# A change to a kernel

A Trainium2 kernel in Tile. Each change is traced through the code before it is run; then its result is given, and at the end why.

## The inputs

From the reference program:

~~~python
kernel_name = 'mk_conv_preact_d2_conv_nhwc96_29db72'
~~~

The reference program's inputs, by name, type and shape:

~~~text
x: float32 [1, 64, 64, 96]
L0_conv_in_proj_w: float32 [96, 384]
L0_conv_conv_w: float32 [192, 1, 3, 3]
L0_conv_conv_b: float32 [192]
L0_conv_x_proj_w: float32 [192, 38]
L0_conv_dt_proj_w: float32 [6, 192]
L0_conv_dt_proj_b: float32 [192]
L0_conv_A_log: float32 [192, 16]
L0_conv_D_skip: float32 [192]
L0_conv_out_proj_w: float32 [192, 96]
L0_conv_ln_g: float32 [192]
L0_conv_ln_b: float32 [192]
L1_conv_W_in: float32 [384, 96]
L1_conv_conv_w: float32 [192, 3]
L1_conv_conv_b: float32 [192]
L1_conv_W_x: float32 [38, 192]
L1_conv_W_dt: float32 [192, 6]
L1_conv_b_dt: float32 [192]
L1_conv_A_log: float32 [192, 16]
L1_conv_D: float32 [192]
L1_conv_W_out: float32 [96, 192]
~~~

## The kernel

This version passes the check below. Lines that stand in the diff are not repeated here, as marked.

~~~python
from contextlib import ExitStack
import numpy as np
import concourse.bass as bass
import concourse.tile as tile
from concourse import mybir
from concourse._compat import with_exitstack
from concourse.masks import make_identity
F32 = mybir.dt.float32
AF = mybir.ActivationFunctionType
ALU = mybir.AluOpType
PSUM = bass.MemoryType.PSUM
DRAM = bass.MemoryType.DRAM
H = W = 64
L = H * W
C = 96
DI = 192
NS = 16
R = 6
E = R + 2 * NS
P = 128
HALF = DI - P
GRP = 3
NB = 512
NCH = L // NB
CH = 1024
NSC = L // CH
GN_EPS = 1e-5
LN_EPS = 1e-5
UNITS = ([(n,) for n in range(NS)], [(n, n + NS // 2) for n in range(NS // 2)])
A_COL = (0, NS)
CB, DTB, DSK, LNG, LNB, ALOG = 0, 2, 4, 6, 8, 10
NVEC = ALOG + NS + NS // 2
def _log1p_coefficients(degree=9):
    cheb, poly = np.polynomial.chebyshev, np.polynomial.polynomial
    nodes = np.cos((np.arange(degree + 1) + 0.5) * np.pi / (degree + 1))
    at = (nodes + 1) / 2
    in_x = cheb.cheb2poly(cheb.chebfit(nodes, np.log1p(at) / at, degree))
    out = np.zeros(1)
    for a in in_x[::-1]:
# ... lines 40 to 45 stand in the diff
def group_norm_scale(nc, sb, ps, grp, stats, name):
    mv = sb.tile([C, 2], F32, name=f"mv_{name}")
    nc.vector.bn_aggr(mv, stats)
    mean, dev, rstd = (sb.tile([C, 1], F32, name=f"{x}_{name}") for x in ("mean", "dev", "rstd"))
    p0 = ps.tile([C, 1], F32, tag="gn", name=f"gn0_{name}")
    nc.tensor.matmul(p0, grp, mv[:, 0:1], start=True, stop=True)
    nc.vector.tensor_scalar(mean, p0, 1.0 / GRP, None, ALU.mult)
    nc.vector.tensor_sub(dev, mv[:, 0:1], mean)
    nc.vector.scalar_tensor_tensor(dev, dev, dev, mv[:, 1:2], ALU.mult, ALU.add)
    p1 = ps.tile([C, 1], F32, tag="gn", name=f"gn1_{name}")
    nc.tensor.matmul(p1, grp, dev, start=True, stop=True)
    nc.vector.tensor_scalar(rstd, p1, 1.0 / GRP, GN_EPS, ALU.mult, ALU.add)
    nc.scalar.activation(rstd, rstd, AF.Sqrt)
    nc.vector.reciprocal(rstd, rstd)
    return mean, rstd
def load_layer(nc, sb, vec, w_z, w_x, dt_w, w_out, name):
    lay = {}
    lay["vec"] = sb.tile([P, NVEC], F32, name=f"vec_{name}")
    nc.sync.dma_start(lay["vec"], vec)
    lay["A"] = sb.tile([P, NVEC - ALOG], F32, name=f"A_{name}")
    nc.scalar.activation(lay["A"], lay["vec"][:, ALOG:], AF.Exp)
    nc.vector.tensor_scalar(lay["A"], lay["A"], -1.0, None, ALU.mult)
    lay["w_z"] = sb.tile([C, 2, P], F32, name=f"wz_{name}")
    nc.scalar.dma_start(lay["w_z"], w_z)
    lay["dt_w"] = sb.tile([R, 2, P], F32, name=f"dtw_{name}")
    nc.scalar.dma_start(lay["dt_w"], dt_w)
    for key, src, n in (("w_x", w_x, E), ("w_out", w_out, C)):
        lay[key] = [
            sb.tile([P, n], F32, name=f"{key}0_{name}"),
            sb.tile([HALF, n], F32, name=f"{key}1_{name}"),
        ]
        nc.sync.dma_start(lay[key][0], src[0:P])
        nc.sync.dma_start(lay[key][1], src[P:DI])
    return lay
def over_inner(nc, out, w, rhs0, rhs1):
    nc.tensor.matmul(out, w[0], rhs0, start=True, stop=False)
    nc.tensor.matmul(out, w[1], rhs1, start=False, stop=True)
def conv_in(nc, lay, u, sb, ps, w_in, conv_w, taps, shifted, dbl, name):
    wi = sb.tile([C, 2 * P], F32, name=f"wi_{name}")
    nc.sync.dma_start(wi, w_in)
    cw = sb.tile([C, taps, 2 * P], F32, name=f"cw_{name}")
    nc.scalar.dma_start(
        cw.rearrange("p k d -> p (k d)"),
        conv_w.rearrange("o k d -> o (k d)").to_broadcast([C, taps * 2 * P]),
    )
    for k in range(taps):
        nc.vector.tensor_mul(cw[:, k, :], cw[:, k, :], wi)
    for c in range(NCH):
        col = bass.ts(c, NB)
        for t in range(2):
            pc = ps.tile([P, NB], F32, tag="conv", bufs=3, name=f"pc_{name}_{c}_{t}")
            for k in range(taps):
                nc.tensor.matmul(
                    pc, cw[:, k, t * P : (t + 1) * P], shifted(c, k),
                    start=(k == 0), stop=(k == taps - 1),
                )
            nc.scalar.activation(
                u[:, t, col], pc, AF.Silu, bias=lay["vec"][:, CB + t : CB + t + 1]
            )
        pd = ps.tile([E, NB], F32, tag="dbl", bufs=2, name=f"pd_{name}_{c}")
        over_inner(nc, pd, lay["w_x"], u[:, 0, col], u[0:HALF, 1, col])
        nc.vector.tensor_copy(dbl[:, col], pd)
def make_dt(nc, tc, lay, t, dt, dbl_dram, name):
    bias = lay["vec"][:, DTB + t : DTB + t + 1]
    with tc.tile_pool(name=f"dt_{name}", bufs=2) as sb, tc.tile_pool(
        name=f"dtp_{name}", bufs=2, space=PSUM
    ) as ps:
        for c in range(NCH):
            col = bass.ts(c, NB)
            low = sb.tile([R, NB], F32, tag="low", name=f"low_{name}_{c}")
            nc.sync.dma_start(low, dbl_dram[0:R, col])
            pv = ps.tile([P, NB], F32, tag="pv", name=f"pv_{name}_{c}")
            nc.tensor.matmul(pv, lay["dt_w"][:, t, :], low, start=True, stop=True)
            e = sb.tile([P, NB], F32, tag="e", name=f"e_{name}_{c}")
            nc.scalar.activation(e, pv, AF.Abs, bias=bias)
            nc.scalar.activation(e, e, AF.Exp, scale=-1.0)
            nc.vector.tensor_scalar(dt[:, col], pv, bias, 0.0, ALU.add, ALU.max)
            p = sb.tile([P, NB], F32, tag="p", name=f"p_{name}_{c}")
            nc.vector.tensor_scalar(p, e, LOG1P[-1], None, ALU.mult)
            for a in LOG1P[-2::-1]:
                nc.vector.scalar_tensor_tensor(p, p, a, e, ALU.add, ALU.mult)
            nc.vector.tensor_add(dt[:, col], dt[:, col], p)
def load_states(nc, out, dbl_dram, first, states, c):
    share = P // len(states)
    for i, n in enumerate(states):
        row = dbl_dram[first + n : first + n + 1, bass.ts(c, CH)]
        nc.sync.dma_start(out[i * share : (i + 1) * share, :], row.to_broadcast([share, CH]))
def scan_tile(nc, lay, t, dt, w, gates, dbl_dram, fold, gate_bias, y, pools, name):
    units = UNITS[t]
    for ui, states in enumerate(units):
        a = lay["A"][:, A_COL[t] + ui : A_COL[t] + ui + 1]
        tag = f"{name}_{ui}"
        b, cc, da = [], [], []
        for c in range(NSC):
            b.append(pools["B"].tile([P, CH], F32, tag="B", name=f"B_{tag}_{c}"))
            load_states(nc, b[c], dbl_dram, R, states, c)
            cc.append(pools["C"].tile([P, CH], F32, tag="C", name=f"C_{tag}_{c}"))
            load_states(nc, cc[c], dbl_dram, R + NS, states, c)
            da.append(pools["dA"].tile([P, CH], F32, tag="dA", name=f"dA_{tag}_{c}"))
            nc.scalar.activation(da[c], dt[:, bass.ts(c, CH)], AF.Exp, scale=a)
        for gi, (backward, cum) in enumerate(gates):
            start = ui == 0 and gi == 0
            stop = ui == len(units) - 1 and gi == len(gates) - 1
            carry = 0.0
            for c in range(NSC)[:: -1 if backward else 1]:
                col = bass.ts(c, CH)
                if gi == 0:
                    nc.vector.tensor_mul(b[c], b[c], w[:, col])
                if cum is None:
                    f, into = b[c], b[c]
                else:
                    into = pools["g"].tile([P, CH], F32, tag="g", name=f"g_{tag}_{gi}_{c}")
                    nc.scalar.activation(into, cum[:, col], AF.Sigmoid, scale=a, bias=gate_bias)
                    nc.vector.tensor_mul(into, into, b[c])
                    f = into
                h = pools["h"].tile([P, CH], F32, tag="h", name=f"h_{tag}_{gi}_{c}")
                if backward:
                    nc.vector.tensor_tensor_scan(
                        reverse(h), reverse(da[c]), reverse(f), carry, ALU.mult, ALU.add
                    )
                    carry = h[:, 0:1]
                else:
                    nc.vector.tensor_tensor_scan(h, da[c], f, carry, ALU.mult, ALU.add)
                    carry = h[:, CH - 1 : CH]
                nc.vector.tensor_mul(into, h, cc[c])
                for k in range(CH // NB):
                    nc.tensor.matmul(
# ... lines 173 to 218 stand in the diff
            eng.dma_start(
# ... lines 220 to 237 stand in the diff
                pad[:, 1 + c * rows : 1 + (c + 1) * rows, 1 : W + 1],
# ... lines 239 to 247 stand in the diff
        nc.sync.dma_start(dbl_rows, dbl)
        dblc = sb.tile([E, L], F32, name="dblc")
        nc.vector.tensor_copy(
            dblc.rearrange("p (w h) -> p w h", h=H), dbl.rearrange("p (h w) -> p w h", w=W)
        )
        nc.scalar.dma_start(dbl_cols, dblc)
    for t in range(2):
        with tc.tile_pool(name=f"seq{t}", bufs=5) as seq:
            def seq_tile(name):
# ... lines 257 to 281 stand in the diff
                        to.rearrange("p (w h) -> p w h", h=H), of.rearrange("p (h w) -> p w h", w=W)
                    )
# ... lines 284 to 310 stand in the diff
            over_inner(nc, pm, mones, u[:, 0, col], u[0:HALF, 1, col])
            sq = sb.tile([P, 2, NB], F32, tag="sq", name=f"sq_{c}")
            for t in range(2):
                nc.vector.tensor_sub(u[:, t, col], u[:, t, col], pm)
                nc.scalar.activation(sq[:, t, :], u[:, t, col], AF.Square)
# ... lines 316 to 322 stand in the diff
                    u[:, t, col], u[:, t, col], gsc[t], sd, ALU.mult, ALU.mult
                )
        for c in range(NCH):
            col = bass.ts(c, NB)
            xc = sb.tile([C, NB], F32, tag="xc", name=f"xc_{c}")
            nc.sync.dma_start(xc, xT_dram[:, col])
            xn = sb.tile([C, NB], F32, tag="xn", name=f"xn_{c}")
# ... lines 330 to 348 stand in the diff
                pad1[:, 2 + c * NB : 2 + (c + 1) * NB], x1[:, bass.ts(c, NB)],
                mean1, rstd1, ALU.subtract, ALU.mult,
# ... lines 351 to 364 stand in the diff
                pools = {
                    k: st.enter_context(tc.tile_pool(name=f"{k}1_{t}", bufs=n))
                    for k, n in (("B", 6), ("C", 6), ("dA", 6), ("h", 3))
                }
# ... lines 369 to 380 stand in the diff
        for c in range(NCH):
            col = bass.ts(c, NB)
# ... lines 383 to 406 stand in the diff
    columns = [_tiles(v).reshape(2, P).T for v in (conv_b, dt_b, d, g, b)]
    low, high = a_log[P:, : NS // 2], a_log[P:, NS // 2 :]
    return np.concatenate([*columns, a_log[:P], np.concatenate([low, high])], axis=1)
def kernel(**inputs):
    import concourse.bacc as _bacc
    from concourse.bass_utils import run_bass_kernel_spmd as _run
    i = {k: np.asarray(v) for k, v in inputs.items()}
    l0 = {k[len("L0_conv_") :]: v for k, v in i.items() if k.startswith("L0_conv_")}
    l1 = {k[len("L1_conv_") :]: v for k, v in i.items() if k.startswith("L1_conv_")}
    w_in1 = l1["W_in"].T
    none = l1["D"]
    arrays = {
        "x": i["x"].reshape(L, C),
        "w_in0": _tiles(l0["in_proj_w"][:, :DI]),
        "w_z0": _tiles(l0["in_proj_w"][:, DI:]).reshape(C, 2, P),
        "cw0": _tiles(l0["conv_w"].reshape(DI, 9).T)[None],
        "w_x0": l0["x_proj_w"],
        "dt_w0": _tiles(l0["dt_proj_w"]).reshape(R, 2, P),
        "w_out0": l0["out_proj_w"],
        "vec0": _vectors(
            l0["conv_b"], l0["dt_proj_b"], l0["D_skip"], l0["ln_g"], l0["ln_b"], l0["A_log"]
        ),
        "w_in1": _tiles(w_in1[:, :DI]),
        "w_z1": _tiles(w_in1[:, DI:]).reshape(C, 2, P),
        "cw1": _tiles(l1["conv_w"].T)[None],
        "w_x1": l1["W_x"].T,
        "dt_w1": _tiles(l1["W_dt"].T).reshape(R, 2, P),
        "w_out1": l1["W_out"].T,
        "vec1": _vectors(l1["conv_b"], l1["b_dt"], l1["D"], none, none, l1["A_log"]),
    }
    arrays = {k: np.ascontiguousarray(v) for k, v in arrays.items()}
    nc = _bacc.Bacc("TRN2", target_bir_lowering=False, num_devices=1)
    args = [
        nc.dram_tensor(f"in_{k}", v.shape, mybir.dt.from_np(v.dtype), kind="ExternalInput").ap()
        for k, v in arrays.items()
    ]
    args.append(nc.dram_tensor("out_0", (L, C), F32, kind="ExternalOutput").ap())
    with tile.TileContext(nc) as tc:
        tile_kernel(tc, *args)
    r = _run(nc, [{f"in_{k}": v for k, v in arrays.items()}], core_ids=[0])
    return r.results[0]["out_0"].reshape(i["x"].shape)
~~~

## The check

Each version is built for the chip and then run in the instruction-level simulator with its race detector on. The run must end, and the outputs must be finite and agree with the reference within bounds. A version can fail by a data race, a semaphore race, a deadlock, NaN or inf, wrong values, a read of memory that it has not written, or a refusal by the build. The simulator fills memory that was never written with NaN and refuses most reads of bytes that still belong to an earlier tile. Tile gives a tile its slot at its first write; tiles of one tag take their slots in the order in which the code first writes them, while other ready work may be reordered; a deadlock over slots is found when the kernel is built.

## Change 1, to the kernel above

~~~diff
--- before.py
+++ after.py
@@ -40,6 +40,32 @@
         out = poly.polyadd(poly.polymul(out, [-1.0, 2.0]), [a])
     return [float(a) for a in out]
 LOG1P = _log1p_coefficients()
+WCLASS = ((0, 1, 160), (1, 2, 80), (2, 4, 56), (4, 16, 32))
+DIRS = 4
+WT = 192
+WIN = WCLASS[0][2]
+GONE = -105.0
+def _log1p_quadratics(degree=8):
+    cheb, poly = np.polynomial.chebyshev, np.polynomial.polynomial
+    nodes = np.cos((np.arange(degree + 1) + 0.5) * np.pi / (degree + 1))
+    at = (nodes + 1) / 2
+    in_x = cheb.cheb2poly(cheb.chebfit(nodes, np.log1p(at) / at, degree))
+    p = np.zeros(1)
+    for a in in_x[::-1]:
+        p = poly.polyadd(poly.polymul(p, [-1.0, 2.0]), [a])
+    roots = [z for z in poly.polyroots(p) if z.imag > 0]
+    assert len(roots) == degree // 2
+    return float(p[-1]), [(-float(z.real), float(z.imag) ** 2) for z in roots]
+LOG1P_S, LOG1P_Q = _log1p_quadratics()
+def free(ap, *dims, at=0):
+    return bass.AP(ap.tensor, ap.offset + at, [list(ap.ap[0]), *(list(d) for d in dims)])
+def window_classes(t):
+    found, at = [], 0
+    for lo, hi, steps in WCLASS:
+        hi = min(hi, NS // (1 + t))
+        found.append((lo, hi - lo, steps, at))
+        at += (hi - lo) * DIRS * steps
+    return found, at
 def reverse(ap):
     part, (step, n) = ap.ap
     return bass.AP(ap.tensor, ap.offset + (n - 1) * step, [list(part), [-step, n]])
@@ -173,46 +199,14 @@
                         y[:, c * CH + k * NB : c * CH + (k + 1) * NB],
                         fold[t], into[:, bass.ts(k, NB)], start=start, stop=stop,
                     )
-@with_exitstack
-def tile_kernel(
-    ctx: ExitStack, tc: tile.TileContext, x, w_in0, w_z0, cw0, w_x0, dt_w0, w_out0, vec0,
-    w_in1, w_z1, cw1, w_x1, dt_w1, w_out1, vec1, out,
-):
-    nc = tc.nc
-    const = ctx.enter_context(tc.tile_pool(name="const", bufs=1))
-    dram = ctx.enter_context(tc.tile_pool(name="dram", bufs=1, space=DRAM))
-    inner = ctx.enter_context(tc.tile_pool(name="inner", bufs=1))
-    ident = const.tile([P, P], F32, name="ident")
-    make_identity(nc, ident)
-    both = const.tile([P, P], F32, name="both")
-    nc.vector.tensor_copy(both, ident)
-    nc.vector.tensor_add(both[:, 0:HALF], both[:, 0:HALF], ident[:, HALF:P])
-    nc.vector.tensor_copy(both[:, HALF:P], both[:, 0:HALF])
-    fold = (ident, both)
-    grp = const.tile([C, C], F32, name="grp")
-    nc.gpsimd.memset(grp, 1.0)
-    for sign, base in ((1, 0), (-1, GRP - 1)):
-        nc.gpsimd.affine_select(
-            out=grp, in_=grp, compare_op=ALU.is_ge, fill=0.0, base=base,
-            pattern=[[-GRP * sign, C // GRP], [0, GRP]], channel_multiplier=sign,
-        )
-    ones = const.tile([P, P], F32, name="ones")
-    nc.gpsimd.memset(ones, 1.0)
-    gate_bias = const.tile([P, 1], F32, name="gate_bias")
-    nc.gpsimd.memset(gate_bias, -float(np.log(np.float64(np.float32(1e-12)))))
-    ln_eps = const.tile([P, 1], F32, name="ln_eps")
-    nc.gpsimd.memset(ln_eps, LN_EPS)
-    lay0 = load_layer(nc, const, vec0, w_z0, w_x0, dt_w0, w_out0, "0")
-    lay1 = load_layer(nc, const, vec1, w_z1, w_x1, dt_w1, w_out1, "1")
-    d4 = const.tile([P, 2], F32, name="d4")
-    nc.vector.tensor_scalar(d4, lay0["vec"][:, DSK : DSK + 2], 4.0, None, ALU.mult)
-    xT_dram = dram.tile([C, L], F32, name="xT_dram")
-    dbl_rows = dram.tile([E, L], F32, name="dbl_rows")
-    dbl_cols = dram.tile([E, L], F32, name="dbl_cols")
-    dbl_1 = dram.tile([E, L], F32, name="dbl_1")
-    u = inner.tile([P, 2, L], F32, tag="u", name="u0")
-    with tc.tile_pool(name="a", bufs=1) as sb, tc.tile_pool(name="ap", bufs=1, space=PSUM) as ps:
-        xt = sb.tile([P, L // P, C], F32, name="xt")
+def layer0_front(nc, tc, out, keep, k, x, xT_dram, name):
+    pad = out.tile([C, H + 2, W + 2], F32, name=f"pad{name}")
+    nc.gpsimd.memset(pad, 0.0)
+    norm = keep.tile([C, 2], F32, name=f"norm0{name}")
+    with tc.tile_pool(name=f"front{name}", bufs=1) as sb, tc.tile_pool(
+        name=f"frontp{name}", bufs=1, space=PSUM
+    ) as ps:
+        xt = sb.tile([P, L // P, C], F32, name=f"xt{name}")
         for q in range(4):
             n = L // P // 4
             eng = nc.sync if q % 2 == 0 else nc.scalar
@@ -220,18 +214,16 @@
                 xt[:, q * n : (q + 1) * n, :],
                 x[q * n * P : (q + 1) * n * P].rearrange("(c p) d -> p c d", p=P),
             )
-        xT = sb.tile([C, L], F32, name="xT")
-        stats = sb.tile([C, NCH, nc.vector.BN_STATS_DIM], F32, name="stats0")
+        xT = sb.tile([C, L], F32, name=f"xT{name}")
+        stats = sb.tile([C, NCH, nc.vector.BN_STATS_DIM], F32, name=f"stats0{name}")
         for c in range(NCH):
-            pt = ps.tile([C, NB], F32, tag="tr", bufs=2, name=f"pt_{c}")
-            for k in range(NB // P):
-                nc.tensor.transpose(pt[:, bass.ts(k, P)], xt[:, c * (NB // P) + k, :], ident)
+            pt = ps.tile([C, NB], F32, tag="tr", bufs=2, name=f"pt{name}_{c}")
+            for j in range(NB // P):
+                nc.tensor.transpose(pt[:, bass.ts(j, P)], xt[:, c * (NB // P) + j, :], k["ident"])
             nc.scalar.copy(xT[:, bass.ts(c, NB)], pt)
             nc.vector.bn_stats(stats[:, c, :], xT[:, bass.ts(c, NB)])
         nc.sync.dma_start(xT_dram, xT)
-        mean0, rstd0 = group_norm_scale(nc, const, ps, grp, stats, "0")
-        pad = sb.tile([C, H + 2, W + 2], F32, name="pad")
-        nc.gpsimd.memset(pad, 0.0)
+        mean0, rstd0 = group_norm_scale(nc, sb, ps, k["grp"], stats, f"0{name}")
         rows = NB // W
         for c in range(NCH):
             nc.vector.tensor_scalar(
@@ -239,9 +231,223 @@
                 xT[:, bass.ts(c, NB)].rearrange("p (h w) -> p h w", w=W),
                 mean0, rstd0, ALU.subtract, ALU.mult,
             )
+        nc.vector.tensor_copy(norm[:, 0:1], mean0)
+        nc.vector.tensor_copy(norm[:, 1:2], rstd0)
+    return pad, (norm[:, 0:1], norm[:, 1:2])
+def tap_weights(nc, sb, w_in, conv_w, taps, name):
+    wi = sb.tile([C, 2 * P], F32, name=f"wi_{name}")
+    nc.sync.dma_start(wi, w_in)
+    cw = sb.tile([C, taps, 2 * P], F32, name=f"cw_{name}")
+    nc.scalar.dma_start(
+        cw.rearrange("p k d -> p (k d)"),
+        conv_w.rearrange("o k d -> o (k d)").to_broadcast([C, taps * 2 * P]),
+    )
+    for j in range(taps):
+        nc.vector.tensor_mul(cw[:, j, :], cw[:, j, :], wi)
+    return cw
+def softplus(nc, sb, dt, pv, bias, k, shape, name):
+    e, acc, q = (sb.tile([P, *shape], F32, tag=f"sp{n}", name=f"sp{n}_{name}") for n in "eaq")
+    nc.scalar.activation(e, pv, AF.Abs, bias=bias)
+    nc.scalar.activation(e, e, AF.Exp, scale=-1.0)
+    nc.scalar.activation(dt, pv, AF.Relu, bias=bias)
+    of = e
+    for i, (_, b) in enumerate(LOG1P_Q):
+        if i:
+            q = sb.tile([P, *shape], F32, tag="spq", name=f"spq_{name}_{i}")
+        nc.scalar.activation(q, e, AF.Square, bias=k["quad"][:, i : i + 1])
+        nc.vector.scalar_tensor_tensor(acc, q, b, of, ALU.add, ALU.mult)
+        of = acc
+    nc.vector.scalar_tensor_tensor(dt, acc, LOG1P_S, dt, ALU.mult, ALU.add)
+def windows(nc, tc, k, lay, uw, keep, dram, flag):
+    dblw_dram = dram.tile([E, DIRS, WT], F32, name="dblw_dram")
+    classes = [window_classes(t) for t in range(2)]
+    n_col = classes[0][1]
+    rows_dram = dram.tile([2, 2, n_col], F32, name="rows_dram")
+    with tc.tile_pool(name="win", bufs=1) as sb, tc.tile_pool(
+        name="winp", bufs=1, space=PSUM
+    ) as ps:
+        dblw = sb.tile([E, DIRS, WT], F32, name="dblw")
+        for h in range(2):
+            pd = ps.tile([E, 2, WT], F32, tag="wp", bufs=2, name=f"pdw_{h}")
+            for t in range(2):
+                nc.tensor.matmul(
+                    pd, lay["w_x"][t], uw[0 : P if t == 0 else HALF, t, 2 * h : 2 * h + 2, :],
+                    start=(t == 0), stop=(t == 1),
+                )
+            nc.scalar.copy(dblw[:, 2 * h : 2 * h + 2, :], pd)
+        nc.sync.dma_start(dblw_dram, dblw)
+        for part in range(2):
+            for shift, (found, _) in ((0, classes[0]), (NS // 2, classes[1])):
+                for first, n, steps, at in found:
+                    row = R + part * NS + shift + first
+                    nc.sync.dma_start(
+                        rows_dram[part, shift // 8, at : at + n * DIRS * steps].rearrange(
+                            "(n d s) -> n d s", d=DIRS, s=steps
+                        ),
+                        dblw_dram[row : row + n, :, 0:steps],
+                    )
+        ys = []
+        for t in range(2):
+            found, n_col = classes[t]
+            flat = {}
+            for part, key in enumerate("BC"):
+                flat[key] = sb.tile([P, n_col], F32, name=f"w{key}_{t}")
+                for i in range(1 + t):
+                    share = P // (1 + t)
+                    nc.sync.dma_start(
+                        flat[key][i * share : (i + 1) * share, :],
+                        rows_dram[part, i : i + 1, 0:n_col].to_broadcast([share, n_col]),
+                    )
+            dt = sb.tile([P, DIRS, WIN], F32, name=f"wdt_{t}")
+            bias = lay["vec"][:, DTB + t : DTB + t + 1]
+            for h in range(2):
+                two = slice(2 * h, 2 * h + 2)
+                pv = ps.tile([P, 2, WIN], F32, tag="wp", bufs=2, name=f"pvw_{t}_{h}")
+                nc.tensor.matmul(
+                    pv, lay["dt_w"][:, t, :], dblw[0:R, two, 0:WIN], start=True, stop=True
+                )
+                softplus(nc, sb, dt[:, two, :], pv, bias, k, (2, WIN), f"w{t}{h}")
+            w = sb.tile([P, DIRS, WIN], F32, name=f"ww_{t}")
+            nc.vector.tensor_mul(w, dt, uw[:, t, :, 0:WIN])
+            cum = sb.tile([P, DIRS, WIN], F32, name=f"wcum_{t}")
+            nc.vector.tensor_tensor_scan(
+                free(cum, (1, DIRS * WIN)), free(k["within"], (1, DIRS * WIN)),
+                free(dt, (1, DIRS * WIN)), 0.0, ALU.mult, ALU.add,
+            )
+            da, g = (sb.tile([P, n_col], F32, tag=f"w{n}", name=f"w{n}_{t}") for n in ("da", "g"))
+            ends = sb.tile([P, NS // (1 + t), DIRS], F32, name=f"ends_{t}")
+            for func in (AF.Exp, AF.Sigmoid):
+                for first, n, steps, at in found:
+                    for i in range(n):
+                        a = lay["A"][:, A_COL[t] + first + i : A_COL[t] + first + i + 1]
+                        dims = (steps, DIRS), (1, steps)
+                        at_i = at + i * DIRS * steps
+                        if func == AF.Exp:
+                            nc.scalar.activation(
+                                free(da, *dims, at=at_i), dt[:, :, 0:steps], func, scale=a
+                            )
+                        else:
+                            nc.scalar.activation(
+                                free(g, *dims, at=at_i), cum[:, :, 0:steps], func,
+                                scale=a, bias=k["gate_bias"],
+                            )
+            for first, n, steps, at in found:
+                nc.vector.tensor_tensor(
+                    ends[:, first : first + n, :],
+                    free(lay["A"], (1, n), (0, DIRS), at=A_COL[t] + first),
+                    free(cum, (0, n), (WIN, DIRS), at=steps - 1), ALU.mult,
+                )
+                some = free(flat["B"], (DIRS * steps, n), (steps, DIRS), (1, steps), at=at)
+                nc.vector.tensor_tensor(
+                    some, some, free(w, (0, n), (WIN, DIRS), (1, steps)), ALU.mult
+                )
+                nc.gpsimd.memset(free(da, (steps, n * DIRS), at=at), 0.0)
+            nc.vector.tensor_mul(g, g, flat["B"])
+            h = flat["B"]
+            nc.vector.tensor_tensor_scan(h, da, g, 0.0, ALU.mult, ALU.add)
+            nc.vector.tensor_mul(g, h, flat["C"])
+            y = keep.tile([P, DIRS, WT], F32, name=f"wy_{t}")
+            nc.gpsimd.memset(y, 0.0)
+            for ci, (first, n, steps, at) in enumerate(found):
+                part = y[:, :, 0:steps]
+                if n == 1:
+                    nc.vector.tensor_add(part, part, free(g, (steps, DIRS), (1, steps), at=at))
+                    continue
+                total = sb.tile([P, DIRS, steps], F32, name=f"wsum_{t}_{ci}")
+                nc.vector.tensor_reduce(
+                    free(total, (1, DIRS * steps)),
+                    free(g, (1, DIRS * steps), (DIRS * steps, n), at=at),
+                    mybir.AxisListType.X, ALU.add,
+                )
+                nc.vector.tensor_add(part, part, total)
+            if t == 1:
+                both = y
+                y = keep.tile([P, DIRS, WT], F32, name="wy_both")
+                for h in range(2):
+                    py = ps.tile([P, 2, WT], F32, tag="wp", bufs=2, name=f"pyw_{h}")
+                    nc.tensor.matmul(
+                        py, k["fold"][1], both[:, 2 * h : 2 * h + 2, :], start=True, stop=True
+                    )
+                    nc.scalar.copy(y[:, 2 * h : 2 * h + 2, :], py)
+            ys.append(y)
+            worst = sb.tile([P, 1], F32, name=f"worst_{t}")
+            nc.vector.tensor_reduce(
+                worst, free(ends, (1, NS // (1 + t) * DIRS)), mybir.AxisListType.X, ALU.max
+            )
+            if t == 0:
+                worst0 = worst
+        nc.vector.tensor_max(worst, worst, worst0)
+        pf = ps.tile([1, P], F32, tag="wp", bufs=2, name="pflag")
+        nc.tensor.transpose(pf, worst, k["ident"])
+        most = sb.tile([1, 1], F32, name="most")
+        nc.vector.tensor_reduce(most, pf, mybir.AxisListType.X, ALU.max)
+        nc.vector.tensor_scalar(flag, most, GONE, None, ALU.is_gt)
+    return ys
+def add_windows(nc, v, ys):
+    for t, y in enumerate(ys):
+        at = t * L
+        for d in range(DIRS):
+            if d < 2:
+                dims = ((-1, WT),) if d else ((1, WT),)
+                src = free(y, (1, WT), at=d * WT)
+            else:
+                s = -1 if d == 3 else 1
+                dims = (s, WT // H), (s * W, H)
+                src = free(y, (H, WT // H), (1, H), at=d * WT)
+            to = free(v, *dims, at=at + (L - 1 if d % 2 else 0))
+            nc.vector.tensor_add(to, to, src)
+def layer0_short(nc, tc, k, lay, x, w_in, conv_w, v, xT_dram, dram, keep, flag):
+    with tc.tile_pool(name="a", bufs=1) as sb, tc.tile_pool(name="ap", bufs=1, space=PSUM) as ps:
+        pad, norm = layer0_front(nc, tc, sb, keep, k, x, xT_dram, "")
+        cw = tap_weights(nc, sb, w_in, conv_w, 9, "0")
+        uw = sb.tile([P, 2, DIRS, WT], F32, name="uw")
+        rows, side = NB // W, WT // H
+        for t in range(2):
+            bias = lay["vec"][:, CB + t : CB + t + 1]
+            pe = ps.tile([P, 2, H, side], F32, tag="conv", bufs=3, name=f"pe_{t}")
+            for j in range(9):
+                nc.tensor.matmul(
+                    pe, cw[:, j, t * P : (t + 1) * P],
+                    free(pad, (W - side, 2), (W + 2, H), (1, side), at=j // 3 * (W + 2) + j % 3),
+                    start=(j == 0), stop=(j == 8),
+                )
+            for d in (2, 3):
+                s = -1 if d == 3 else 1
+                at = 2 * H * side - 1 if d == 3 else 0
+                nc.scalar.activation(
+                    uw[:, t, d, :].rearrange("p (w h) -> p w h", h=H),
+                    free(pe, (s, side), (s * side, H), at=at), AF.Silu, bias=bias,
+                )
+        for c in (0, NCH - 1, *range(1, NCH - 1)):
+            col = bass.ts(c, NB)
+            for t in range(2):
+                pc = ps.tile([P, NB], F32, tag="conv", bufs=3, name=f"pc_0_{c}_{t}")
+                for j in range(9):
+                    nc.tensor.matmul(
+                        pc, cw[:, j, t * P : (t + 1) * P],
+                        pad[:, c * rows + j // 3 : (c + 1) * rows + j // 3, j % 3 : j % 3 + W],
+                        start=(j == 0), stop=(j == 8),
+                    )
+                u = sb.tile([P, NB], F32, tag="u", bufs=3, name=f"u_0_{c}_{t}")
+                nc.scalar.activation(u, pc, AF.Silu, bias=lay["vec"][:, CB + t : CB + t + 1])
+                if c == 0:
+                    nc.gpsimd.tensor_copy(uw[:, t, 0, :], u[:, 0:WT])
+                if c == NCH - 1:
+                    nc.gpsimd.tensor_copy(uw[:, t, 1, :], reverse(u[:, NB - WT : NB]))
+                nc.vector.tensor_scalar(v[:, t, col], u, k["d4"][:, t : t + 1], None, ALU.mult)
+            if c == NCH - 1:
+                ys = windows(nc, tc, k, lay, uw, sb, dram, flag)
+        add_windows(nc, v, ys)
+    return norm
+def layer0_general(nc, tc, k, lay, x, w_in, conv_w, u, xT_dram, dram, keep):
+    dbl_rows = dram.tile([E, L], F32, name="dbl_rows")
+    dbl_cols = dram.tile([E, L], F32, name="dbl_cols")
+    with tc.tile_pool(name="a", bufs=1) as sb, tc.tile_pool(name="ap", bufs=1, space=PSUM) as ps:
+        pad, norm = layer0_front(nc, tc, sb, keep, k, x, xT_dram, "g")
+        rows = NB // W
         dbl = sb.tile([E, L], F32, name="dbl0")
         conv_in(
-            nc, lay0, u, sb, ps, w_in0, cw0, 9,
+            nc, lay, u, sb, ps, w_in, conv_w, 9,
             lambda c, k: pad[:, c * rows + k // 3 : (c + 1) * rows + k // 3, k % 3 : k % 3 + W],
             dbl, "0",
         )
@@ -257,25 +463,25 @@
                 return seq.tile([P, L], F32, tag="seq", name=f"{name}_{t}")
             def cumulate(dt, name):
                 cf, cb = seq_tile(f"cf{name}"), seq_tile(f"cb{name}")
-                one = ones[:, 0:1].to_broadcast([P, L])
+                one = k["ones"][:, 0:1].to_broadcast([P, L])
                 nc.vector.tensor_tensor_scan(cf, one, dt, 0.0, ALU.mult, ALU.add)
                 nc.vector.tensor_tensor_scan(
                     reverse(cb), one, reverse(dt), 0.0, ALU.mult, ALU.add
                 )
                 return [(False, cf), (True, cb)]
             dt = seq_tile("dt")
-            make_dt(nc, tc, lay0, t, dt, dbl_rows, f"0_{t}")
+            make_dt(nc, tc, lay, t, dt, dbl_rows, f"g0_{t}")
             w = seq_tile("w")
             nc.vector.tensor_mul(w, dt, u[:, t, :])
             gates = cumulate(dt, "r")
             with ExitStack() as st:
                 pools = {
                     k: st.enter_context(tc.tile_pool(name=f"{k}_{t}", bufs=n))
-                    for k, n in (("B", 5), ("C", 5), ("dA", 6), ("g", 3), ("h", 2))
+                    for k, n in (("B", 4), ("C", 4), ("dA", 4), ("g", 2), ("h", 2))
                 }
                 yp = st.enter_context(tc.tile_pool(name=f"y_{t}", bufs=1, space=PSUM))
                 y = yp.tile([P, L], F32, tag="y", name=f"yr_{t}")
-                scan_tile(nc, lay0, t, dt, w, gates, dbl_rows, fold, gate_bias, y, pools, f"r{t}")
+                scan_tile(nc, lay, t, dt, w, gates, dbl_rows, k["fold"], k["gate_bias"], y, pools, f"r{t}")
                 dtc, wc = seq_tile("dtc"), seq_tile("wc")
                 for to, of in ((dtc, dt), (wc, w)):
                     nc.scalar.copy(
@@ -284,27 +490,23 @@
                 for c in range(NCH):
                     col = bass.ts(c, NB)
                     nc.vector.scalar_tensor_tensor(
-                        u[:, t, col], u[:, t, col], d4[:, t : t + 1], y[:, col], ALU.mult, ALU.add
+                        u[:, t, col], u[:, t, col], k["d4"][:, t : t + 1], y[:, col], ALU.mult, ALU.add
                     )
                 gates = cumulate(dtc, "c")
                 y = yp.tile([P, L], F32, tag="y", name=f"yc_{t}")
-                scan_tile(nc, lay0, t, dtc, wc, gates, dbl_cols, fold, gate_bias, y, pools, f"c{t}")
+                scan_tile(nc, lay, t, dtc, wc, gates, dbl_cols, k["fold"], k["gate_bias"], y, pools, f"c{t}")
                 for c in range(NCH):
                     nw = NB // H
                     view = u[:, t, :].rearrange("p (h w) -> p w h", w=W)[:, bass.ts(c, nw), :]
                     nc.vector.tensor_add(
                         view, view, y[:, bass.ts(c, NB)].rearrange("p (w h) -> p w h", h=H)
                     )
-    res = ctx.enter_context(tc.tile_pool(name="res", bufs=1))
-    x1 = res.tile([C, L], F32, name="x1")
-    pad1 = res.tile([C, L + 2], F32, name="pad1")
-    stats = res.tile([C, NCH, nc.vector.BN_STATS_DIM], F32, name="stats1")
+    return norm
+def layer0_out(nc, tc, k, lay, u, mean0, rstd0, xT_dram, x1, stats):
     with tc.tile_pool(name="e", bufs=2) as sb, tc.tile_pool(name="ep", bufs=2, space=PSUM) as ps:
-        gsc = [lay0["vec"][:, LNG + t : LNG + t + 1] for t in range(2)]
-        bsc = [lay0["vec"][:, LNB + t : LNB + t + 1] for t in range(2)]
-        mones = [const.tile([P, P], F32, name="mones")]
-        nc.vector.tensor_scalar(mones[0], ones, 1.0 / DI, None, ALU.mult)
-        mones.append(mones[0][0:HALF, :])
+        gsc = [lay["vec"][:, LNG + t : LNG + t + 1] for t in range(2)]
+        bsc = [lay["vec"][:, LNB + t : LNB + t + 1] for t in range(2)]
+        mones = k["mones"]
         for c in range(NCH):
             col = bass.ts(c, NB)
             pm = ps.tile([P, NB], F32, tag="pm", name=f"pm_{c}")
@@ -316,7 +518,7 @@
             pq = ps.tile([P, NB], F32, tag="pq", name=f"pq_{c}")
             over_inner(nc, pq, mones, sq[:, 0, :], sq[0:HALF, 1, :])
             sd = sb.tile([P, NB], F32, tag="sd", name=f"sd_{c}")
-            nc.scalar.activation(sd, pq, AF.Sqrt, bias=ln_eps)
+            nc.scalar.activation(sd, pq, AF.Sqrt, bias=k["ln_eps"])
             nc.vector.reciprocal(sd, sd)
             for t in range(2):
                 nc.vector.scalar_tensor_tensor(
@@ -330,19 +532,19 @@
             nc.vector.tensor_scalar(xn, xc, mean0, rstd0, ALU.subtract, ALU.mult)
             for t in range(2):
                 pz = ps.tile([P, NB], F32, tag="pz", name=f"pz0_{c}_{t}")
-                nc.tensor.matmul(pz, lay0["w_z"][:, t, :], xn, start=True, stop=True)
+                nc.tensor.matmul(pz, lay["w_z"][:, t, :], xn, start=True, stop=True)
                 sz = sb.tile([P, NB], F32, tag="sz", name=f"sz0_{c}_{t}")
                 nc.scalar.activation(sz, pz, AF.Silu)
                 nc.vector.scalar_tensor_tensor(
                     u[:, t, col], u[:, t, col], bsc[t], sz, ALU.add, ALU.mult
                 )
             po = ps.tile([C, NB], F32, tag="po", name=f"po0_{c}")
-            over_inner(nc, po, lay0["w_out"], u[:, 0, col], u[0:HALF, 1, col])
+            over_inner(nc, po, lay["w_out"], u[:, 0, col], u[0:HALF, 1, col])
             nc.vector.tensor_add(x1[:, col], po, xc)
             nc.vector.bn_stats(stats[:, c, :], x1[:, col])
-    u = inner.tile([P, 2, L], F32, tag="u", name="u1")
+def layer1(nc, tc, k, lay, w_in, conv_w, u, x1, pad1, stats, dbl_1, out):
     with tc.tile_pool(name="f", bufs=1) as sb, tc.tile_pool(name="fp", bufs=1, space=PSUM) as ps:
-        mean1, rstd1 = group_norm_scale(nc, const, ps, grp, stats, "1")
+        mean1, rstd1 = group_norm_scale(nc, sb, ps, k["grp"], stats, "1")
         nc.gpsimd.memset(pad1[:, 0:2], 0.0)
         for c in range(NCH):
             nc.vector.tensor_scalar(
@@ -351,14 +553,14 @@
             )
         dbl = sb.tile([E, L], F32, name="dbl1")
         conv_in(
-            nc, lay1, u, sb, ps, w_in1, cw1, 3,
+            nc, lay, u, sb, ps, w_in, conv_w, 3,
             lambda c, k: pad1[:, c * NB + k : (c + 1) * NB + k], dbl, "1",
         )
         nc.sync.dma_start(dbl_1, dbl)
     for t in range(2):
         with tc.tile_pool(name=f"seq1{t}", bufs=1) as seq:
             dt = seq.tile([P, L], F32, name=f"dt1_{t}")
-            make_dt(nc, tc, lay1, t, dt, dbl_1, f"1_{t}")
+            make_dt(nc, tc, lay, t, dt, dbl_1, f"1_{t}")
             w = seq.tile([P, L], F32, name=f"w1_{t}")
             nc.vector.tensor_mul(w, dt, u[:, t, :])
             with ExitStack() as st:
@@ -369,12 +571,12 @@
                 yp = st.enter_context(tc.tile_pool(name=f"y1_{t}", bufs=1, space=PSUM))
                 y = yp.tile([P, L], F32, tag="y", name=f"y1_{t}")
                 scan_tile(
-                    nc, lay1, t, dt, w, [(False, None)], dbl_1, fold, None, y, pools, f"s{t}"
+                    nc, lay, t, dt, w, [(False, None)], dbl_1, k["fold"], None, y, pools, f"s{t}"
                 )
                 for c in range(NCH):
                     col = bass.ts(c, NB)
                     nc.vector.scalar_tensor_tensor(
-                        u[:, t, col], u[:, t, col], lay1["vec"][:, DSK + t : DSK + t + 1],
+                        u[:, t, col], u[:, t, col], lay["vec"][:, DSK + t : DSK + t + 1],
                         y[:, col], ALU.mult, ALU.add,
                     )
     with tc.tile_pool(name="g", bufs=2) as sb, tc.tile_pool(name="gp", bufs=2, space=PSUM) as ps:
@@ -383,24 +585,93 @@
             for t in range(2):
                 pz = ps.tile([P, NB], F32, tag="pz", name=f"pz1_{c}_{t}")
                 nc.tensor.matmul(
-                    pz, lay1["w_z"][:, t, :], pad1[:, 2 + c * NB : 2 + (c + 1) * NB],
+                    pz, lay["w_z"][:, t, :], pad1[:, 2 + c * NB : 2 + (c + 1) * NB],
                     start=True, stop=True,
                 )
                 sz = sb.tile([P, NB], F32, tag="sz", name=f"sz1_{c}_{t}")
                 nc.scalar.activation(sz, pz, AF.Silu)
                 nc.vector.tensor_mul(u[:, t, col], u[:, t, col], sz)
             po = ps.tile([P, NB // P, C], F32, tag="po", name=f"po1_{c}")
-            for k in range(NB // P):
-                tok = slice(c * NB + k * P, c * NB + (k + 1) * P)
+            for j in range(NB // P):
+                tok = slice(c * NB + j * P, c * NB + (j + 1) * P)
                 for i, (lhsT, rhs) in enumerate((
-                    (u[:, 0, tok], lay1["w_out"][0]),
-                    (u[0:HALF, 1, tok], lay1["w_out"][1]),
-                    (x1[:, tok], ident[0:C, 0:C]),
+                    (u[:, 0, tok], lay["w_out"][0]),
+                    (u[0:HALF, 1, tok], lay["w_out"][1]),
+                    (x1[:, tok], k["ident"][0:C, 0:C]),
                 )):
-                    nc.tensor.matmul(po[:, k, :], lhsT, rhs, start=(i == 0), stop=(i == 2))
+                    nc.tensor.matmul(po[:, j, :], lhsT, rhs, start=(i == 0), stop=(i == 2))
             ob = sb.tile([P, NB // P, C], F32, tag="ob", name=f"ob_{c}")
             nc.scalar.copy(ob, po)
             nc.sync.dma_start(out[col].rearrange("(k p) d -> p k d", p=P), ob)
+@with_exitstack
+def tile_kernel(
+    ctx: ExitStack, tc: tile.TileContext, x, w_in0, w_z0, cw0, w_x0, dt_w0, w_out0, vec0,
+    w_in1, w_z1, cw1, w_x1, dt_w1, w_out1, vec1, out,
+):
+    nc = tc.nc
+    const = ctx.enter_context(tc.tile_pool(name="const", bufs=1))
+    dram = ctx.enter_context(tc.tile_pool(name="dram", bufs=1, space=DRAM))
+    k = {}
+    k["ident"] = ident = const.tile([P, P], F32, name="ident")
+    make_identity(nc, ident)
+    both = const.tile([P, P], F32, name="both")
+    nc.vector.tensor_copy(both, ident)
+    nc.vector.tensor_add(both[:, 0:HALF], both[:, 0:HALF], ident[:, HALF:P])
+    nc.vector.tensor_copy(both[:, HALF:P], both[:, 0:HALF])
+    k["fold"] = (ident, both)
+    k["grp"] = grp = const.tile([C, C], F32, name="grp")
+    nc.gpsimd.memset(grp, 1.0)
+    for sign, base in ((1, 0), (-1, GRP - 1)):
+        nc.gpsimd.affine_select(
+            out=grp, in_=grp, compare_op=ALU.is_ge, fill=0.0, base=base,
+            pattern=[[-GRP * sign, C // GRP], [0, GRP]], channel_multiplier=sign,
+        )
+    k["ones"] = const.tile([P, P], F32, name="ones")
+    nc.gpsimd.memset(k["ones"], 1.0)
+    mones = const.tile([P, P], F32, name="mones")
+    nc.gpsimd.memset(mones, 1.0 / DI)
+    k["mones"] = (mones, mones[0:HALF, :])
+    k["gate_bias"] = const.tile([P, 1], F32, name="gate_bias")
+    nc.gpsimd.memset(k["gate_bias"], -float(np.log(np.float64(np.float32(1e-12)))))
+    k["ln_eps"] = const.tile([P, 1], F32, name="ln_eps")
+    nc.gpsimd.memset(k["ln_eps"], LN_EPS)
+    k["quad"] = const.tile([P, len(LOG1P_Q)], F32, name="quad")
+    for i, (a, _) in enumerate(LOG1P_Q):
+        nc.gpsimd.memset(k["quad"][:, i : i + 1], a)
+    k["within"] = const.tile([P, DIRS, WIN], F32, name="within")
+    nc.gpsimd.memset(k["within"], 1.0)
+    nc.gpsimd.memset(k["within"][:, :, 0:1], 0.0)
+    lay0 = load_layer(nc, const, vec0, w_z0, w_x0, dt_w0, w_out0, "0")
+    lay1 = load_layer(nc, const, vec1, w_z1, w_x1, dt_w1, w_out1, "1")
+    k["d4"] = const.tile([P, 2], F32, name="d4")
+    nc.vector.tensor_scalar(k["d4"], lay0["vec"][:, DSK : DSK + 2], 4.0, None, ALU.mult)
+    xT_dram = dram.tile([C, L], F32, name="xT_dram")
+    dbl_1 = dram.tile([E, L], F32, name="dbl_1")
+    flag = const.tile([1, 1], mybir.dt.int32, name="flag")
+    flag_dram = dram.tile([1, 1], mybir.dt.int32, name="flag_dram")
+    def run(general):
+        g = "g" if general else ""
+        with tc.tile_pool(name=f"res{g}", bufs=1) as res:
+            u = res.tile([P, 2, L], F32, name=f"u{g}")
+            if general:
+                norm = layer0_general(
+                    nc, tc, k, lay0, x, w_in0, cw0, u, xT_dram, dram, res
+                )
+            else:
+                norm = layer0_short(
+                    nc, tc, k, lay0, x, w_in0, cw0, u, xT_dram, dram, res, flag
+                )
+                nc.sync.dma_start(flag_dram, flag)
+            with tc.tile_pool(name=f"one{g}", bufs=1) as one:
+                x1 = one.tile([C, L], F32, name=f"x1{g}")
+                pad1 = one.tile([C, L + 2], F32, name=f"pad1{g}")
+                stats = one.tile([C, NCH, nc.vector.BN_STATS_DIM], F32, name=f"stats1{g}")
+                layer0_out(nc, tc, k, lay0, u, *norm, xT_dram, x1, stats)
+                layer1(nc, tc, k, lay1, w_in1, cw1, u, x1, pad1, stats, dbl_1, out)
+    run(False)
+    open_gates = nc.values_load(flag_dram, min_val=0, max_val=1)
+    with tc.If(open_gates > 0):
+        run(True)
 def _tiles(a):
     return np.concatenate([a[..., :P], a[..., P:], a[..., P:]], axis=-1)
 def _vectors(conv_b, dt_b, d, g, b, a_log):
~~~

### Trace

1. Hunks in order.
 - Constants: `WCLASS`, `DIRS`=4, `WT`=192, `WIN`=160, `GONE`, a quadratic form of log1p, `free` and `window_classes`.
 - `layer0_front` splits off the transpose and group norm: pad in `out`, norm in `keep`, pools `front`/`frontp`.
 - New: `tap_weights`, `softplus`, `windows` (pool `win`, PSUM tag `wp` bufs 2, DRAM `dblw_dram`, `rows_dram`), `add_windows`, `layer0_short`.
 - `layer0_general` keeps the old path with pools B, C, dA of 4 and g, h of 2. `layer0_out` and `layer1` become functions.
 - `tile_kernel` runs the short path, loads `flag_dram`, and runs the general path in `tc.If`.

2. Can the assert in `_log1p_quadratics` fire? The degree is 8 and four pairs must be complex. The target is smooth on [0,1] with its singularity at -1, so its coefficients alternate almost geometrically. Nine such terms have roots like the ninth roots of unity without the real one, which suggests four pairs. `(q + b) * of` with q=(e - re)^2 starts from `of = e`, and the last line multiplies by `LOG1P_S` and adds Relu: that is softplus.

3. Window layout. For t=0 the class starts are 0, 640, 960, 1408, and the total is 1408+12*128=2944. For t=1 the last class holds 4 states, so the total is 1920. Does t=1 read the right rows? Row 0 has t=0's layout, whose first 1920 columns are states 0..7 at the same offsets. Row 1 is written with `shift`=8, `shift // 8`=1, up to 1920. `rows_dram[part, i : i + 1, 0:n_col]` reads nothing past 1920 for t=1. The tail of row 1 is never read.

4. Edge convolution. `free(pad, (W - side, 2), (W + 2, H), (1, side), at=...)` takes step 61 twice, 66 for 64 rows, 1 for 3. At j=8 the offset is 134 and the last element is 134+61+4158+2=4355, the last of 66*66. The output `pe` is 384 fp32, 1536 B in one bank. Direction 2 reads w step 1, h step 3; direction 3 starts at 383 with -1 and -3, which is w=63, h=63. Both match the column order w*64+h.

5. Is `uw` fully written before `windows`? Directions 2 and 3 come before the chunk loop. The loop order is 0, 7, 1..6; c=0 writes direction 0 from `u[:, 0:WT]`, c=7 writes direction 1 reversed, both for both t. The call stands after the t loop of c=7. GpSimd copies only SBUF `u` there, so its ban on PSUM is kept.

6. `windows` PSUM: `pd` and `py` are 1536 B, `pv` 1280 B, `pf` 512 B. Two `wp` banks plus three `conv` banks make five; `frontp` is closed by then. In the general path 3+2 banks plus `tr` 2 and `gn` 1 make eight.

7. Do scans cross segments? `within` is 0 at step 0 of each direction, so `cum` restarts. `nc.gpsimd.memset(free(da, (steps, n * DIRS), at=at), 0.0)` zeroes every segment's first multiplier after Exp writes it. First trip: class 0 at 0, 160, 320, 480. Last trip t=0: 1408 with step 32, 48 times, ending at 2912. Sigmoid fills `g` on the same segments, so no column stays unwritten.

8. Overwriting: `h = flat["B"]` is written by the scan after `g *= flat["B"]` has read it. Tile orders such WAR pairs from its access history, and `free` keeps `ap.tensor`, as `reverse` does.

9. Operand dimensions: `some` and `w` use three free dimensions, which fits the three 3-D patterns the Trainium skill gives for the two-input tensor form. All two-input operands start at partition 0, so the quadrant hang condition does not arise. The scan and reduce operands are fp32 in SBUF.

10. Reduction: `free(g, (1, DIRS * steps), (DIRS * steps, n), at=at)` puts states innermost, and axis X sums them into a [P, 4*steps] view. `y` is zeroed to 192 columns first. For t=1 `fold[1]` adds the halves into both halves. The positional order of `tensor_reduce` and the name `tensor_max` cannot be settled from the printed lines.

11. `add_windows`: direction 3 of t=1 goes to L + L-1 with (-1,3), (-64,64), reaching down to 8191-2-4032=4157, within the tile's row. The source uses (64,3), (1,64) at d*192. `v` is written for all c before this, and the dependencies on `v` are traced.

12. Is dropping later steps right? `ends` is A*cum at the last window step of each state and direction. If all are at most -105, the gate afterwards is at most sigmoid(27.6-105), about e^-77, and the state has decayed alike. Otherwise `is_gt` sets the flag and the exact path rewrites `out`. Values agree either way.

13. Space, short path: const about 12 KiB, `u` 32 KiB, pool `a` about 48 KiB (pad 17424 B, cw 9216, uw 6144, u 6144, three y of 3072, wi 1024), `win` about 86 KiB. That is near 178 KiB of 208. Layer 1: 12+32+32+32+84=192 KiB plus trifles. General: 12+32+80+64=188 KiB.

14. Slot deadlock with four B, C, dA? Each unit fills four of each (NSC=4), and the next unit's first write waits until its predecessor's readers finish, none of which needs the next unit. `h` with 2: chunk c+1 reads chunk c's carry, and c+2 takes c's slot after that. In `softplus` each `spq` tile is read by one instruction before the next one is written. No cycle appears.

15. Names: `k` is now a dict. The comprehension and lambda `k` have their own scope, and the loops in `layer0_front` and `layer1` use `j`. `*norm` supplies mean and rstd, held in `res`, which outlives `layer0_out`. `u` in `layer1` is the reused tile, whose earlier readers are tracked.

16. Flag: int32 from `most`, sent by `nc.sync.dma_start(flag_dram, flag)`, then `values_load`. Is the load ordered after the DMA? The DRAM tile is tracked by Tile; how `values_load` takes a DRAM tile is unseen. Repeated tile and pool names in the second run (`f`, `wi_1`) are likewise builder behaviour. `out`, `xT_dram` and `dbl_1` are rewritten inside the If, scheduled as a unit after the first run.

17. Weighing: no certain fault was found. The remaining risks are builder refusals over `values_load` or call signatures, then ordering of the flag. The riskiest new access is the hand-built window views of `da` and `g`, closed by `at += (hi - lo) * DIRS * steps` and the per-state fill of every segment. The forecast is a pass.

Verdict before the run: it passes the check (chance of passing: 76 in 100).

### Result

The version passed the check. It also gave the right result on a Trainium2 chip.

## Why change 1 passed

A near version read memory that it had not written, or went out of bounds:

~~~text
RuntimeError: Attempt to read data for sbuf tensor u_132 (id: 33) accessed memory that's partially uninitialized
~~~

From that version to this one:

~~~diff
--- before.py
+++ after.py
@@ -259,5 +259,5 @@
         of = acc
     nc.vector.scalar_tensor_tensor(dt, acc, LOG1P_S, dt, ALU.mult, ALU.add)
-def windows(nc, tc, k, lay, uw, v, dram, flag):
+def windows(nc, tc, k, lay, uw, keep, dram, flag):
     dblw_dram = dram.tile([E, DIRS, WT], F32, name="dblw_dram")
     classes = [window_classes(t) for t in range(2)]
@@ -287,4 +287,5 @@
                         dblw_dram[row : row + n, :, 0:steps],
                     )
+        ys = []
         for t in range(2):
             found, n_col = classes[t]
@@ -346,5 +347,5 @@
             nc.vector.tensor_tensor_scan(h, da, g, 0.0, ALU.mult, ALU.add)
             nc.vector.tensor_mul(g, h, flat["C"])
-            y = sb.tile([P, DIRS, WT], F32, name=f"wy_{t}")
+            y = keep.tile([P, DIRS, WT], F32, name=f"wy_{t}")
             nc.gpsimd.memset(y, 0.0)
             for ci, (first, n, steps, at) in enumerate(found):
@@ -362,5 +363,5 @@
             if t == 1:
                 both = y
-                y = sb.tile([P, DIRS, WT], F32, name="wy_both")
+                y = keep.tile([P, DIRS, WT], F32, name="wy_both")
                 for h in range(2):
                     py = ps.tile([P, 2, WT], F32, tag="wp", bufs=2, name=f"pyw_{h}")
@@ -369,15 +370,5 @@
                     )
                     nc.scalar.copy(y[:, 2 * h : 2 * h + 2, :], py)
-            at = t * L
-            for d in range(DIRS):
-                if d < 2:
-                    dims = ((-1, WT),) if d else ((1, WT),)
-                    src = free(y, (1, WT), at=d * WT)
-                else:
-                    s = -1 if d == 3 else 1
-                    dims = (s, WT // H), (s * W, H)
-                    src = free(y, (H, WT // H), (1, H), at=d * WT)
-                to = free(v, *dims, at=at + (L - 1 if d % 2 else 0))
-                nc.vector.tensor_add(to, to, src)
+            ys.append(y)
             worst = sb.tile([P, 1], F32, name=f"worst_{t}")
             nc.vector.tensor_reduce(
@@ -392,4 +383,18 @@
         nc.vector.tensor_reduce(most, pf, mybir.AxisListType.X, ALU.max)
         nc.vector.tensor_scalar(flag, most, GONE, None, ALU.is_gt)
+    return ys
+def add_windows(nc, v, ys):
+    for t, y in enumerate(ys):
+        at = t * L
+        for d in range(DIRS):
+            if d < 2:
+                dims = ((-1, WT),) if d else ((1, WT),)
+                src = free(y, (1, WT), at=d * WT)
+            else:
+                s = -1 if d == 3 else 1
+                dims = (s, WT // H), (s * W, H)
+                src = free(y, (H, WT // H), (1, H), at=d * WT)
+            to = free(v, *dims, at=at + (L - 1 if d % 2 else 0))
+            nc.vector.tensor_add(to, to, src)
 def layer0_short(nc, tc, k, lay, x, w_in, conv_w, v, xT_dram, dram, keep, flag):
     with tc.tile_pool(name="a", bufs=1) as sb, tc.tile_pool(name="ap", bufs=1, space=PSUM) as ps:
@@ -432,5 +437,6 @@
                 nc.vector.tensor_scalar(v[:, t, col], u, k["d4"][:, t : t + 1], None, ALU.mult)
             if c == NCH - 1:
-                windows(nc, tc, k, lay, uw, v, dram, flag)
+                ys = windows(nc, tc, k, lay, uw, sb, dram, flag)
+        add_windows(nc, v, ys)
     return norm
 def layer0_general(nc, tc, k, lay, x, w_in, conv_w, u, xT_dram, dram, keep):
~~~

The easiest place to break is `add_windows`, whose `tensor_add(to, to, src)` reads `v` before it writes it. The chunk loop runs 0, 7, 1 to 6, and `windows` is called inside it at `c == NCH - 1`, its second trip. By then only columns 0 to 511 and 3584 to 4095 of each half of `v` are written.

Directions 0 and 1 touch columns 0 to 191 and 3904 to 4095, which are written. Directions 2 and 3 take three columns of every one of the 64 image rows, so they also touch chunks 1 to 6.

The near version made these additions inside `windows`. Its message names `u_132` as partially uninitialized; likely this is the `u` that `run` passes as `v`, first read too early at direction 2 with t=0. Had the read been allowed, the later `tensor_scalar(v[:, t, col], ...)` would have overwritten the sums in chunks 1 to 6 (not run).

Here `windows` only returns `ys`, and `add_windows(nc, v, ys)` stands after the loop. The `y` tiles come from `keep`, which is `layer0_short`'s pool `a`, so they outlive pool `win`. The rule, that a read such as this `tensor_add`'s needs an earlier write of the same bytes, is drawn from the message; the order comes from the code.

The trace in hindsight. The forecast was right. Step 11 decided it, with "`v` is written for all c before this". Step 17 nevertheless ranked the views of `da` and `g` as the riskiest access, not this read of `v`.

Step 9 is false in "The scan and reduce operands are fp32 in SBUF": `tensor_reduce(most, pf, ...)` reads `pf`, a PSUM tile. The PSUM page lets VectorE read PSUM, so it is legal.

Recounted and right: 2944 and 1920 columns, offset 4355, last reset 2912, lowest index 4157, and about 178, 192 and 188 KiB.

Step 2's root pattern was a guess, and steps 10 and 16 left the `tensor_reduce` and `tensor_max` calls, `values_load` and repeated names open. The pass settles that the assert holds, that these calls build and run, and that the repeated names build; whether the body of the `If` was executed is not shown.

To carry over. When a change accumulates in place into a buffer that a reordered loop fills chunk by chunk, list which chunks are written at the call, and compare them with every column that the strided destination reads.
